# A change to a kernel

A Trainium2 kernel in raw Bass. Each change is traced through the code before it is run; then its result is given, and at the end why.

## The inputs

From the reference program:

~~~python
kernel_name = 'mk_gnn_preln_d2_gnn_r64_27f813'
~~~

The reference program's inputs, by name, type and shape:

~~~text
x: float32 [256, 1024]
src: int32 [8448]
dst: int32 [8448]
edge_weight: float32 [8448]
L0_gnn_W_hh: float32 [2048, 1024]
L0_gnn_b_hh: float32 [1024]
L0_gnn_W_oo: float32 [2048, 1024]
L0_gnn_b_oo: float32 [1024]
L0_gnn_W_ho: float32 [2048, 1024]
L0_gnn_b_ho: float32 [1024]
L0_gnn_W_a: float32 [1024, 1]
L0_gnn_b_a: float32 [1]
L0_gnn_W_hn: float32 [2048, 1024]
L0_gnn_b_hn: float32 [1024]
L0_gnn_W_on: float32 [2048, 1024]
L0_gnn_b_on: float32 [1024]
L1_gnn_bias: float32 [1024]
~~~

## The kernel

This version passes the check below. Parts that the changes do not touch are left out, as marked.

~~~python
import concourse.bass as bass
from concourse import mybir
from contextlib import ExitStack
P = 128
N = 256
NT = N // P
D = 1024
KC = D // P
HALF = 512
E = 8448
ET = E // P
NH = 64
OO_TILES = 5
BEFORE_OO = 48
HO = list(range(1 + OO_TILES, ET))
OO = list(range(1, 1 + OO_TILES))
LOT = 3
HH_LOT = 6
def lots():
    end = len(HO) - LOT
    parts = [HO[i:i + LOT] for i in range(0, BEFORE_OO, LOT)] + [OO[:LOT], OO[LOT:]]
    parts += [HO[i:i + LOT] for i in range(BEFORE_OO, end, LOT)] + [HO[end:end + 2], HO[end + 2:]]
    parts.insert(HH_LOT, [0])
    return parts
LOTS = lots()
NLOTS = len(LOTS)
EARLY = list(range(1 + OO_TILES))
ENTRY = [len(EARLY) + sum(map(len, LOTS[:g])) for g in range(NLOTS + 1)]
COUNTED = EARLY + [t for lot in LOTS for t in lot if t > OO_TILES]
NTH = {t: i for i, t in enumerate(COUNTED)}
LTH = {t: i for i, t in enumerate(t for lot in LOTS for t in lot)}
LAST_OO = [OO[-1] in lot for lot in LOTS].index(True)
GATHERED = [t for lot in LOTS for t in lot if t != 0]
PLACE = {t: i for i, t in enumerate(GATHERED)}
WSLOTS = 5
HALVES = 4
NP = 12
NQ = 8
RING = 9
WRING = 6
LRING = 6
SPLIT = 2 * KC
HH = 2 * KC
PLAIN = 3 * KC
JOBS = 4 * KC
PRE_HEAD = 5
PRE = PRE_HEAD + 4
TOPS = SPLIT + HH - PRE + PLAIN
CHUNKS = TOPS + 2 * KC
PACE = [2, 1, 2, 1, 2] * 3 + [1, 1, 2, 2, 1]
JOBS_FROM = 3
JOBS_IN = [0] * JOBS_FROM + PACE + [0] * (NLOTS - JOBS_FROM - len(PACE))
LATE_TOP, LAST_TOP = 5, 6
FREED = len(GATHERED) - NP
LAST_SLOT = [(FREED + n) % NP for n in range(2 * (KC - LAST_TOP))]
ROWS_AT = FREED + len(LAST_SLOT)
ROW_SLOT = ROWS_AT % NP
HN_AT = ROWS_AT + NT
HN_IN_GP = 4
HN_SLOT = [(HN_AT + k) % NP for k in range(HN_IN_GP)]
BREP_AT = HN_AT + HN_IN_GP
BREP_SLOT = BREP_AT % NP
BIASES = 5
LOW0 = 32
NEG = -3.0e38
EPS = 1e-5
TAIL = (0, 1)
FREED_Q = len(GATHERED) - NQ
LATE_TILES, LAST_TILES, HN_TILES = 56, 61, 62
# ... lines 70 to 72 left out
def uses_before(q):
    gone = q - WSLOTS
    if gone < SPLIT:
        return gone + 1
    return gone + PRE + 1 if gone < TOPS else TOPS + PRE + (gone - TOPS) // 2 + 1
def gnn_block(nc, x, edge_ids, edge_w, weights, bias_rows, w_a, b_a, l1_bias, out):
    f32, f32r, bf16, i32 = mybir.dt.float32, mybir.dt.float32r, mybir.dt.bfloat16, mybir.dt.int32
    ALU = mybir.AluOpType
    ACT = mybir.ActivationFunctionType
    AX = mybir.AxisListType
    h_rows = nc.dram_tensor("h_rows", (N, D), f32, kind="Internal").ap()
    p_ho = nc.dram_tensor("p_ho", (N, D), f32, kind="Internal").ap()
    q_ho = nc.dram_tensor("q_ho", (N, D), f32, kind="Internal").ap()
    p_oo = nc.dram_tensor("p_oo", (N, D), f32, kind="Internal").ap()
    q_oo = nc.dram_tensor("q_oo", (N, D), f32, kind="Internal").ap()
    by_tile = lambda t: t.rearrange("(a p) d -> p a d", p=P)
    ctx = ExitStack()
    with ctx:
        sb = lambda name, shape, dt: ctx.enter_context(nc.sbuf_tensor(name, shape, dt))
        pb = lambda name, shape, dt: ctx.enter_context(nc.psum_tensor(name, shape, dt))
        sem = lambda name: ctx.enter_context(nc.semaphore(name))
        def shared(*makes):
            with ExitStack() as part:
                return [part.enter_context(nc.sbuf_tensor(*m)) for m in makes]
        _, hsT = shared(("t_low", [P, 2, NT, D], f32), ("hsT", [P, 2, KC, P], f32))
        x1, AT, Wd, h2, h2T = shared(("x1", [P, NT, D], f32), ("AT", [P, NT, N], f32), ("Wd", [P, NT, N], f32),
                                     ("h2", [P, NT, N], f32), ("h2T", [P, NT, N], f32))
        T = sb("T", [P, 3, NT, D], f32)
        W = sb("W", [P, WSLOTS, D], f32)
# ... lines 102 to 104 left out
        _, inv, off, Z, Ex, zT = shared(("gq_low", [P, FREED_Q % NQ, D], f32), ("inv", [P, NT, N], f32),
                                           ("off", [P, NT, N], f32), ("Z", [P, NT, N], f32), ("Ex", [P, NT, N], f32),
                                           ("zT", [P, KC, NH], f32))
        Gq = sb("Gq", [P, NQ, D], f32)
        RW = sb("RW", [P, WRING, 2, N], f32r)
        _, pre_l = shared(("rl_low", [P, D], f32), ("pre_l", [P, 2, D], f32))
        RL = sb("RL", [P, LRING, 2, N], f32r)
        xs, h = shared(("xs", [P, NT, D], f32), ("h", [P, NT, D], f32))
        _, hs = shared(("gp_low", [P, NP - 2, D], f32), ("hs", [P, 2, D], f32))
# ... lines 114 to 127 left out
        sel = sb("sel", [LOW0 + 32, BIASES], f32)
        ident = sb("ident", [P, P], f32)
        iota = sb("iota", [P, N], f32)
        zero = sb("zero", [P, HALF], bf16)
# ... lines 132 to 157 left out
        A = sb("A", [P, NT, N], f32)
# ... lines 159 to 161 left out
        psG = pb("psG", [P, 4, HALF], f32)
        psB = pb("psB", [P, 2, HALF], f32)
        psA = pb("psA", [P, NT, N], f32)
        psW = pb("psW", [P, NT, N], f32)
        lower, upper = slice(0, NH), slice(NH, P)
        psC = psB[:, 0, :].rearrange("p (c n) -> p c n", n=N)
        psF = psB[:, 1, :].rearrange("p (c n) -> p c n", n=N)
        psS = psB[:, 0, N:N + 2 * 6]
        whole = lambda ps: ps[:, :, :].rearrange("p c n -> p (c n)")
        hT_banks = [psB[:, 0, :], psB[:, 1, :], whole(psA), whole(psW)]
        s_x = [sem(f"x_in{t}") for t in range(NT)]
        s_ids, s_ew, s_wa, s_small = map(sem, ("ids_in", "ew_in", "wa_in", "small_in"))
# ... lines 174 to 199 left out
        s_AT, s_ATc, s_up = sem("AT_made"), sem("AT_copied"), [sem("update_made0"), sem("update_made1")]
        s_Wd, s_st2, s_sd2, s_nb2, s_h2 = sem("Wd_copied"), sem("var2"), sem("std2"), sem("norm2"), sem("h2_made")
        s_h2T, s_h2Tc, s_y, s_o, s_out = sem("h2T_made"), sem("h2T_copied"), sem("y_made"), sem("out_ready"), sem("out_stored")
        s_var, s_sd, s_nb = sem("var1"), sem("std1"), sem("norm1")
# ... lines 204 to 209 left out
        ALL_JOBS = SPLIT + HH + JOBS
# ... lines 211 to 215 left out
            def load(q):
                row = (q if q < SPLIT else q + PRE) * P
                sp.dma_start(W[:, q % WSLOTS, :], weights[row:row + P, :]).then_inc(s_w[q % WSLOTS], 16)
# ... lines 219 to 239 left out
            def load_top(k):
                for q in range(TOPS + 2 * k, TOPS + 2 * k + 2):
                    sp.wait_ge(s_wused, uses_before(q))
                    load(q)
            def load_last(n):
                sp.wait_ge(s_used, FREED + n + 1)
                row = (TOPS + PRE + 2 * LAST_TOP + n) * P
                sp.dma_start(top_w[n], weights[row:row + P, :]).then_inc(s_top[n], 16)
            def load_hn(k):
                if k < HN_IN_GP:
                    sp.wait_ge(s_used, HN_AT + k + 1)
                else:
                    sp.wait_ge(s_wused, uses_before(TOPS + 2 * LAST_TOP + k - HN_IN_GP))
                sp.dma_start(hn_w[k], weights[(CHUNKS + PRE + k) * P:(CHUNKS + PRE + k + 1) * P, :]
                             ).then_inc(s_hn[k], 16)
# ... lines 255 to 283 left out
        def _(pool):
            nc.gpsimd.memset(epst[:, :], EPS).then_inc(s_eps, 1)
            nc.gpsimd.memset(minus[:, :], -1.0)
            nc.gpsimd.memset(unit[:, :], 1.0)
            nc.gpsimd.memset(ident[:, :], 0.0).then_inc(s_pool, 1)
            nc.gpsimd.memset(sel[:, :], 0.0).then_inc(s_pool, 1)
            nc.gpsimd.memset(brow[:, :], 0.0).then_inc(s_pool, 1)
            nc.gpsimd.memset(zero[:, :], 0.0)
            nc.gpsimd.iota(iota[:, :], pattern=[[1, N]], base=0, channel_multiplier=0,
                           allow_small_or_imprecise_dtypes=True)
            pool.wait_ge(s_pool, 3)
            nc.gpsimd.affine_select(out=ident[:, :], in_=ident[:, :], compare_op=ALU.not_equal, fill=1.0, base=0,
                                    pattern=[[-1, P]], channel_multiplier=1)
            nc.gpsimd.affine_select(out=sel[:, :], in_=sel[:, :], compare_op=ALU.not_equal, fill=1.0, base=0,
# ... lines 298 to 344 left out
        def _(act):
# ... lines 346 to 355 left out
            def high(q):
                act.wait_ge(s_w[q % WSLOTS], 16 * (q // WSLOTS + 1))
                if q >= HALVES:
                    act.wait_ge(s_wused, q - HALVES + 1)
                nc.scalar.copy(Wh[:, q % HALVES, :], W[:, q % WSLOTS, :]).then_inc(s_hi, 1)
            def highs(q0, q1):
                for q in range(q0, q1):
                    high(q)
            def evac_even(unit):
                for t in range(NT):
                    if t == 0:
                        act.wait_ge(s_half, unit + 1)
                    else:
                        act.wait_ge(s_wused, (unit + 1) * KC)
                    nc.scalar.copy(T[:, unit, t, 0:HALF], psG[:, 2 * t, :]).then_inc(s_evac, 1)
                    act.wait_ge(s_evac, 2 * unit + t + 1)
                    act.wait_ge(s_evd, 2 * unit + t + 1)
                    act.dma_start(by_tile((p_ho, q_ho)[unit])[:, t, :], T[:, unit, t, :]).then_inc(s_tab[unit], 16)
            def evac(jobs, table):
                act.wait_ge(s_wused, jobs)
                for b in range(2 * NT):
                    nc.scalar.copy(T[:, table, b // 2, b % 2 * HALF:(b % 2 + 1) * HALF], psG[:, b, :]
                                   ).then_inc(s_evac, 1)
            def store(copied, table, dram, stored):
                act.wait_ge(s_evac, copied)
                act.dma_start(by_tile(dram), T[:, table, :, :]).then_inc(stored, 16)
# ... lines 382 to 400 left out
            for r in range(4):
                highs(KC + 4 + r, KC + 5 + r)
                act.wait_ge(s_hsT, r + 1)
                nc.scalar.copy(hsT[:, r // 2, 4 * (r % 2):4 * (r % 2) + 4, :],
                               psB[:, r % 2, :].rearrange("p (k e) -> p k e", e=P)).then_inc(s_hsTc, 1)
            evac_even(1)
            for n, row in enumerate((2, 3, 2)):
                nc.scalar.copy(selk[:, n * NH:(n + 1) * NH], sel[:, row:row + 1].broadcast_to((LOW0 + 32, NH))
                               ).then_inc(s_selk, 1)
            def weight_products(first, tiles):
                for i, t in enumerate(tiles):
                    w = NTH[t]
                    act.wait_ge(s_ohs, first + i + 1)
                    if w >= WRING:
                        act.wait_ge(s_counted, w - WRING + 1)
                    for half, val in enumerate((ewh, ewl)):
                        last = nc.scalar.activation(RW[:, w % WRING, half, :], ohs[:, (first + i) % RING, :].bitcast(f32),
                                                    ACT.Copy, scale=val[:, t:t + 1].bitcast(f32))
                    last.then_inc(s_wprod, 1)
            def logit_product(g, i, half, val):
                n = LTH[LOTS[g][i]]
                if half == 0 and n >= LRING:
                    act.wait_ge(s_placed, n - LRING + 1)
                elif half == 0:
                    act.wait_ge(s_wused, SPLIT + PRE_HEAD)
                return nc.scalar.activation(RL[:, n % LRING, half, :], ohs[:, (ENTRY[g] + i) % RING, :].bitcast(f32),
                                            ACT.Copy, scale=val[:, g % 2, i:i + 1])
# ... lines 428 to 444 left out
            def guard_counts():
                act.wait_ge(s_counted, ET)
                act.wait_ge(s_sum, FREED_Q + 1)
                nc.scalar.activation(inv[:, :, :], psC, ACT.Relu, bias=minus[:, 0:1]).then_inc(s_cm, 1)
                nc.scalar.activation(off[:, :, :], psC, ACT.Relu, bias=unit[:, 0:1], scale=-1.0).then_inc(s_cm, 1)
                act.wait_ge(s_cm, 2)
                nc.scalar.activation(off[:, :, :], off[:, :, :], ACT.Identity, bias=bar[:, 0:1], scale=NEG).then_inc(s_cm, 1)
            def lot_weights(g):
                if LOTS[g][0] > OO_TILES:
                    weight_products(ENTRY[g], LOTS[g])
# ... lines 455 to 489 left out
            act.wait_ge(s_counted, ET)
            nc.scalar.copy(Wd[:, :, :], psW[:, :, :]).then_inc(s_Wd, 1)
            for c in range(NT):
                act.wait_ge(s_ed, c + 1)
                nc.scalar.activation(Ex[:, c, :], Z[:, c, :], ACT.Exp, bias=nm[:, 1, c:c + 1]).then_inc(s_ex, 1)
                nc.scalar.activation(fall[:, c:c + 1], ed[:, c:c + 1], ACT.Exp).then_inc(s_fall, 1)
                if c == 0:
                    act.wait_ge(s_AT, 1)
                    nc.scalar.copy(AT[:, :, 0:P], psB[:, 1, 0:N].rearrange("p (j n) -> p j n", n=P)).then_inc(s_ATc, 1)
            nc.scalar.activation(warm[:, :], epst[:, :], ACT.Sqrt)
            act.wait_ge(s_zT, 1)
            nc.scalar.copy(zT[:, :, :], whole(psW).rearrange("p (k n) -> p k n", n=NH)).then_inc(s_zTc, 1)
            for n, t in enumerate(TAIL):
                act.wait_ge(s_st2, n + 1)
# ... lines 504 to 508 left out
            for n, t in enumerate(TAIL):
                act.wait_ge(s_h2T, n + 1)
                nc.scalar.copy(h2T[:, :, t * P:(t + 1) * P], psB[:, t, 0:N].rearrange("p (j n) -> p j n", n=P)
                               ).then_inc(s_h2Tc, 1)
        @block.vector
        def _(dve):
            steps = [0]
            def mark(ins):
                steps[0] += 1
                ins.then_inc(s_v, 1)
                return steps[0]
            def chain(ins):
                dve.wait_ge(s_v, mark(ins))
            def half_stats(t, b):
                chain(nc.vector.bn_stats(st[:, t, b, :], xs[:, t, b * HALF:(b + 1) * HALF]))
            def variance(t):
                nc.vector.bn_aggr(mv[:, t, :], st[:, t, :, :].rearrange("p b s -> p (b s)")).then_inc(s_var, 1)
            def norm(t):
                dve.wait_ge(s_sd, t + 1)
                chain(nc.vector.reciprocal(rs[:, t:t + 1], sd[:, t:t + 1]))
                nc.vector.scalar_tensor_tensor(out=nb[:, t:t + 1], in0=mv[:, t, 0:1], scalar=-1.0, in1=rs[:, t:t + 1],
                                               op0=ALU.mult, op1=ALU.mult).then_inc(s_nb, 1)
# ... lines 531 to 540 left out
            def low(q):
                dve.wait_ge(s_hi, q + 1)
                nc.vector.tensor_tensor(Wl[:, q % HALVES, :], W[:, q % WSLOTS, :], Wh[:, q % HALVES, :].bitcast(f32),
                                        ALU.subtract).then_inc(s_lo, 1)
# ... lines 545 to 555 left out
            def evac_odd(unit):
                for t in range(NT):
                    if t == 0:
                        dve.wait_ge(s_half, unit + 1)
                    else:
                        dve.wait_ge(s_wused, (unit + 1) * KC)
                    nc.vector.tensor_copy(T[:, unit, t, HALF:D], psG[:, 2 * t + 1, :]).then_inc(s_evd, 1)
# ... lines 563 to 572 left out
            def onehot(n, tile):
                if RING <= n < RING + len(EARLY):
                    dve.wait_ge(s_counted, n + 1 - RING)
                elif n >= RING:
                    dve.wait_ge(s_placed, n + 1 - RING - len(EARLY))
                nc.vector.tensor_scalar(ohs[:, n % RING, :], iota[:, :], idf[:, tile, 0:1], None, ALU.is_equal
                                        ).then_inc(s_ohs, 1)
                nc.vector.tensor_scalar(ohd[:, n % RING, :], iota[:, :], idf[:, tile, 1:2], None, ALU.is_equal
                                        ).then_inc(s_ohd, 1)
            def total(i):
                dve.wait_ge(s_gp[i % NP], 16 * (i // NP + 1))
                dve.wait_ge(s_gq[i % NQ], 16 * (i // NQ + 1))
                nc.vector.tensor_tensor(Gp[:, i % NP, :], Gp[:, i % NP, :], Gq[:, i % NQ, :], ALU.add).then_inc(s_sum, 1)
            def logit(i, col):
                dve.wait_ge(s_sum, i + 1)
                nc.vector.scalar_tensor_tensor(out=Gp[:, i % NP, :], in0=Gp[:, i % NP, :], scalar=0.0, in1=wa[:, :],
                                               op0=ALU.max, op1=ALU.mult, accum_out=col).then_inc(s_used, 1)
            def hh_logit(col):
                dve.wait_ge(s_hhc, 2)
                rows = T[:, 2, 0, :]
                nc.vector.scalar_tensor_tensor(out=rows, in0=rows, scalar=0.0, in1=wa[:, :], op0=ALU.max, op1=ALU.mult,
                                               accum_out=col).then_inc(s_hh, 1)
            def lot_onehots(g, k0, k1):
                if g < NLOTS:
                    for k in range(k0, min(k1, len(LOTS[g]))):
                        onehot(ENTRY[g] + k, LOTS[g][k])
            def lot_start(g):
                if g < NLOTS and LOTS[g][0]:
                    total(PLACE[LOTS[g][0]])
# ... lines 602 to 617 left out
            def few_counts():
                dve.wait_ge(s_few, 2)
                dve.wait_ge(s_wused, SPLIT + 2)
                chain(nc.vector.tensor_scalar(inv_few[:, :, :, :], few[:, :, :, :], 1.0, None, ALU.max))
                chain(nc.vector.reciprocal(inv_few[:, :, :, :], inv_few[:, :, :, :]))
                chain(nc.vector.tensor_scalar(off_few[:, :, :, :], few[:, :, :, :], 0.5, NEG, ALU.is_lt, ALU.mult))
                chain(nc.vector.tensor_scalar(off_few[:, :, :, :], off_few[:, :, :, :], bar[:, 0:1], None, ALU.add))
            def few_max():
                dve.wait_ge(s_Lfew, 2)
                chain(nc.vector.tensor_tensor(L_few[:, :, :, :], L_few[:, :, :, :], inv_few[:, :, :, :], ALU.mult))
                for c in range(NT):
                    last = mark(nc.vector.tensor_tensor_reduce(out=L_few[:, :, c, :], in0=L_few[:, :, c, :],
                                                               in1=off_few[:, :, c, :], scale=1.0, scalar=NEG, op0=ALU.add,
                                                               op1=ALU.max, accum_out=mx[:, 0, c:c + 1]))
                dve.wait_ge(s_v, last)
                nc.vector.tensor_scalar(nm[:, 0, :], mx[:, 0, :], -1.0, None, ALU.mult).then_inc(s_ef, 1)
            def few_sums():
                dve.wait_ge(s_exf, NT)
                chain(nc.vector.tensor_tensor(L_few[:, :, :, :], L_few[:, :, :, :], few[:, :, :, :], ALU.mult))
                chain(nc.vector.tensor_tensor(A[:, :, :], L_few[:, 0, :, :], L_few[:, 1, :, :], ALU.add))
# ... lines 638 to 650 left out
            def inverse(c, c0, c1):
                chain(nc.vector.reciprocal(inv[:, c, c0:c1], inv[:, c, c0:c1]))
            def exp_in(c):
                chain(nc.vector.tensor_tensor(Z[:, c, :], psA[:, c, :], inv[:, c, :], ALU.mult))
                chain(nc.vector.tensor_tensor_reduce(out=Z[:, c, :], in0=Z[:, c, :], in1=off[:, c, :], scale=1.0,
                                                     scalar=mx[:, 0, c:c + 1], op0=ALU.add, op1=ALU.max,
                                                     accum_out=mx[:, 1, c:c + 1]))
                nc.vector.tensor_scalar(nm[:, 1, c:c + 1], mx[:, 1, c:c + 1], -1.0, None, ALU.mult)
                nc.vector.tensor_tensor(ed[:, c:c + 1], mx[:, 0, c:c + 1], mx[:, 1, c:c + 1], ALU.subtract).then_inc(s_ed, 1)
            def alphas(c):
                dve.wait_ge(s_ex, c + 1)
                chain(nc.vector.tensor_tensor(Ex[:, c, :], Ex[:, c, :], psC[:, c, :], ALU.mult))
                dve.wait_ge(s_fall, c + 1)
                chain(nc.vector.scalar_tensor_tensor(out=A[:, c, :], in0=A[:, c, :], scalar=fall[:, c:c + 1],
                                                     in1=Ex[:, c, :], op0=ALU.mult, op1=ALU.add,
                                                     accum_out=den[:, c:c + 1]))
                chain(nc.vector.tensor_scalar(den[:, c:c + 1], den[:, c:c + 1], 0.5, None, ALU.max))
                chain(nc.vector.reciprocal(den[:, c:c + 1], den[:, c:c + 1]))
                nc.vector.tensor_scalar(A[:, c, :], A[:, c, :], den[:, c:c + 1], None, ALU.mult).then_inc(s_alpha, 1)
# ... lines 670 to 679 left out
            dve.wait_ge(s_AT, 2)
            nc.vector.tensor_copy(AT[:, :, P:N], psB[:, 1, N:2 * N].rearrange("p (j n) -> p j n", n=P)).then_inc(s_ATd, 1)
            dve.wait_ge(s_xlo, 16 * 4)
            def new_rows(t, half):
                cols = slice(half * HALF, (half + 1) * HALF)
                dve.wait_ge(s_up[t], half + 1)
                chain(nc.vector.scalar_tensor_tensor(out=x1[:, t, cols], in0=psG[:, 2 * t + half, :], scalar=0.0,
                                                     in1=x1[:, t, cols], op0=ALU.max, op1=ALU.add))
            def rows_stats(t, half):
                return nc.vector.bn_stats(st[:, t, half, :], x1[:, t, half * HALF:(half + 1) * HALF])
            def norm2(n, t):
                dve.wait_ge(s_sd2, n + 1)
                chain(nc.vector.reciprocal(rs[:, t:t + 1], sd[:, t:t + 1]))
                nc.vector.scalar_tensor_tensor(out=nb[:, t:t + 1], in0=mv[:, t, 0:1], scalar=-1.0,
                                               in1=rs[:, t:t + 1], op0=ALU.mult, op1=ALU.mult).then_inc(s_nb2, 1)
# ... lines 695 to 709 left out
            for n, t in enumerate(TAIL):
                dve.wait_ge(s_y, n + 1)
                nc.vector.tensor_tensor(x1[:, t, 0:N], x1[:, t, 0:N], (psW, psA)[t][:, 0, :], ALU.add).then_inc(s_o, 1)
        @block.tensor
        def _(pe):
            pe.wait_ge(s_const, 1)
            for t in range(NT):
                pe.wait_ge(s_h, t + 1)
                for b in range(4):
                    for i in range(2):
                        k = 2 * b + i
                        last = nc.tensor.transpose(hT_banks[b][:, (2 * i + t) * P:(2 * i + t + 1) * P],
                                                   h[:, t, k * P:(k + 1) * P], ident[:, :])
                    if t == NT - 1:
                        last.then_inc(s_hT, 1)
            def clear(bank):
                nc.tensor.matmul(bank, zero[:, 0:P], zero[:, :], start=True, stop=False, skip_group_check=True)
            def free(bank, unit):
                if unit < 2:
                    pe.wait_ge(s_evd if bank % 2 else s_evac, 2 * unit + bank // 2 + 1)
                else:
                    pe.wait_ge(s_evac, 4 * unit - 4 + bank + 1)
            def split_chunk(q, k, opened):
                pe.wait_ge(s_lo, q + 1)
                s = q % HALVES
                for t in range(NT):
                    cols = slice(t * P, (t + 1) * P)
                    for n, (lhs, rhs) in enumerate(((hTh, Wh), (hTh, Wl), (hTl, Wh))):
                        for half in range(2):
                            ins = nc.tensor.matmul(psG[:, 2 * t + half, :], lhs[:, k, cols],
                                                   rhs[:, s, half * HALF:(half + 1) * HALF],
                                                   start=not opened and k == 0 and n == 0,
                                                   stop=k == KC - 1 and n == 2, skip_group_check=True)
                    if k == KC - 1 and t == 0:
                        ins.then_inc(s_half, 1)
                ins.then_inc(s_wused, 1)
            def bias(row, rows, bank, unit):
                for half in range(2):
                    free(bank + half, unit)
                    nc.tensor.matmul(psG[rows, bank + half, :],
                                     selr[:, row:row + 1].broadcast_to((LOW0 + 32, rows.stop - rows.start)),
                                     biases[:, half * HALF:(half + 1) * HALF], start=True, stop=False,
                                     skip_group_check=True)
            everyone = slice(0, P)
            for k in range(KC):
                if k % 2 == 0:
                    pe.wait_ge(s_hTl, k // 2 + 1)
                split_chunk(k, k, False)
                if k == 4:
                    pe.wait_ge(s_hTf, 4)
                    clear(whole(psW))
                    clear(whole(psA))
            pe.wait_ge(s_bl, 1)
            pe.wait_ge(s_bh, 2)
            bias(0, everyone, 0, 0)
            bias(0, everyone, 2, 0)
            for k in range(KC):
                split_chunk(KC + k, k, True)
                r = k
                if r < 4:
                    if r % 2 == 0:
                        pe.wait_ge(s_hg[r // 2], 16)
                    if r >= 2:
                        pe.wait_ge(s_hsTc, r - 1)
                    for q in range(4):
                        kk = 4 * (r % 2) + q
                        last = nc.tensor.transpose(psB[:, r % 2, q * P:(q + 1) * P],
                                                   hs[:, r // 2, kk * P:(kk + 1) * P], ident[:, :])
                    last.then_inc(s_hsT, 1)
            def chunk_in(q):
                pe.wait_ge(s_w[q % WSLOTS], 16 * (q // WSLOTS + 1))
            def place(maps, bank, slot):
                for c in range(NT):
                    for m in maps:
                        ins = nc.tensor.matmul(bank[:, c, :], ohd[:, slot, c * P:(c + 1) * P], m,
                                               start=False, stop=False, skip_group_check=True)
                return ins
            def count(first, tiles):
                for i, t in enumerate(tiles):
                    slot, w = (first + i) % RING, NTH[t]
                    pe.wait_ge(s_ohs, first + i + 1)
                    pe.wait_ge(s_ohd, first + i + 1)
                    if t == HO[0]:
                        pe.wait_ge(s_few, 2)
                        clear(psB[:, 0, :])
                    if t > OO_TILES:
                        place([ohs[:, slot, :]], psC, slot)
                    pe.wait_ge(s_wprod, w + 1)
                    place([RW[:, w % WRING, half, :] for half in range(2)], psW, slot).then_inc(s_counted, 1)
            def early_counts():
                clear(psB[:, 1, :])
                clear(psB[:, 0, :])
                pe.wait_ge(s_ohs, len(EARLY))
                pe.wait_ge(s_ohd, len(EARLY))
                for n, t in enumerate(EARLY):
                    last = place([ohs[:, n % RING, :]], psF if t == 0 else psC, n % RING)
                    if t in (0, OO[-1]):
                        last.then_inc(s_fewc, 1)
            def lot_count(g):
                if g < NLOTS and LOTS[g][0] > OO_TILES:
                    count(ENTRY[g], LOTS[g])
            def lot_place(g):
                for i, t in enumerate(LOTS[g]):
                    n = LTH[t]
                    if t == 0:
                        pe.wait_ge(s_few, 1)
                        clear(psB[:, 1, :])
                    elif t == 1:
                        pe.wait_ge(s_Lfew, 1)
                        clear(psB[:, 1, :])
                    bank = psF if t <= OO_TILES else psA
                    pe.wait_ge(s_lprod, n + 1)
                    place([RL[:, n % LRING, half, :] for half in range(2)], bank, (ENTRY[g] + i) % RING
                          ).then_inc(s_placed, 1)
            pe.wait_ge(s_hsTc, 4)
            early_counts()
            bias(1, everyone, 0, 1)
            for c in range(2):
                for k in range(KC):
                    n = c * KC + k
                    q = SPLIT + n - PRE
                    if n < PRE:
                        pe.wait_ge(s_pre[n], 16)
                    else:
                        chunk_in(q)
                    rows = pre[n] if n < PRE else W[:, q % WSLOTS, :]
                    for half in range(2):
                        last = nc.tensor.matmul(psG[:, half, :], hsT[:, c, k, :], rows[:, half * HALF:(half + 1) * HALF],
                                                start=False, stop=c == 1 and k == KC - 1, skip_group_check=True)
                    last.then_inc(s_wused, 1)
                    i = n - 2
                    if 0 <= i < len(EARLY):
                        count(i, EARLY[i:i + 1])
                    elif i == 6:
                        lot_count(0)
                    elif i == 8:
                        lot_count(1)
                    elif i == 9:
                        lot_place(0)
            def job(j):
                u, k = divmod(j, KC)
                if u < 3:
                    q = SPLIT + HH - PRE + j
                    s = q % WSLOTS
                    chunk_in(q)
                    if u == 0 and k == 0:
                        pe.wait_ge(s_hhc, 2)
                        free(2, 1)
                        free(3, 1)
                    if u == 1 and k == 0:
                        for t in range(NT):
                            bias(4, everyone, 2 * t, 2)
                    for t in range(NT):
                        for half in range(2):
                            if u > 1 and k == 0:
                                free(2 * t + half, 1 + u)
                            last = nc.tensor.matmul(psG[:, 2 * t + half, :], hT[:, k, t * P:(t + 1) * P],
                                                    W[:, s, half * HALF:(half + 1) * HALF],
                                                    start=u != 1 and k == 0, stop=k == KC - 1, skip_group_check=True)
                    last.then_inc(s_wused, 1)
                    return
                q = TOPS + 2 * k
                if k == 0:
                    bias(3, everyone, 2, 4)
                    pe.wait_ge(s_selk, 3)
                    for half in range(2):
                        free(half, 4)
                        nc.tensor.matmul(psG[:, half, :], selk[:, half * NH:half * NH + P],
                                         biases[:, half * HALF:(half + 1) * HALF], start=True, stop=False,
                                         skip_group_check=True)
                if k < LAST_TOP:
                    chunk_in(q)
                    on, hn = W[:, q % WSLOTS, :], W[:, (q + 1) % WSLOTS, :]
                else:
                    n = 2 * (k - LAST_TOP)
                    pe.wait_ge(s_top[n], 16)
                    on, hn = top_w[n], top_w[n + 1]
                for half in range(2):
                    nc.tensor.matmul(psG[:, 2 + half, :], hT[:, k, P:N], on[:, half * HALF:(half + 1) * HALF],
                                     start=False, stop=False, skip_group_check=True)
                if k < LAST_TOP:
                    chunk_in(q + 1)
                else:
                    pe.wait_ge(s_top[n + 1], 16)
                for half in range(2):
                    cols = slice(half * HALF, (half + 1) * HALF)
                    nc.tensor.matmul(psG[(lower, upper)[half], half, :], hT[:, k, 0:NH], hn[:, cols],
                                     start=False, stop=False, skip_group_check=True)
                    last = nc.tensor.matmul(psG[(upper, lower)[half], half, :], hT[:, k, NH:P], on[:, cols],
                                            start=False, stop=False, skip_group_check=True)
                last.then_inc(s_wused, 1)
            pe.wait_ge(s_hTf, 4)
            jobs = iter(range(JOBS))
            for g in range(1, NLOTS):
                for _ in range(JOBS_IN[g]):
                    job(next(jobs))
                if g < NLOTS - 2:
                    lot_count(g + 1)
                if g == NLOTS - 3:
                    lot_count(g + 2)
                lot_place(g)
            for j in jobs:
                job(j)
            def turned(c):
                pe.wait_ge(s_alpha, c + 1)
                for j in range(NT):
                    ins = nc.tensor.transpose(psB[:, 1, c * N + j * P:c * N + (j + 1) * P], A[:, c, j * P:(j + 1) * P],
                                              ident[:, :])
                ins.then_inc(s_AT, 1)
            def sums(k):
                for j in range(NT):
                    ins = nc.tensor.matmul(whole(psW)[:, k * NH:(k + 1) * NH], rows_h[:, j, k * P:(k + 1) * P],
                                           AT[:, j, 0:NH], start=j == 0, stop=j == NT - 1, skip_group_check=True)
                return ins
            def far_rows(half):
                for j in range(NT):
                    ins = nc.tensor.matmul(psG[:, 2 + half, :], AT[:, j, P:N], T[:, 2, j, half * HALF:(half + 1) * HALF],
                                           start=False, stop=j == NT - 1, skip_group_check=True)
                ins.then_inc(s_up[1], 1)
            def hn_rows(half, k):
                return nc.tensor.matmul(psG[(lower, upper)[half], half, :], zT[:, k, :],
                                        hn_w[k][:, half * HALF:(half + 1) * HALF],
                                        start=False, stop=k == KC - 1, skip_group_check=True)
            def on_rows(half, j):
                return nc.tensor.matmul(psG[(upper, lower)[half], half, :], AT[:, j, NH:P],
                                        T[:, 2, j, half * HALF:(half + 1) * HALF],
                                        start=False, stop=j == NT - 1, skip_group_check=True)
            def swapped_stats():
                pe.wait_ge(s_stp, 2)
                nc.tensor.matmul(psS[:, 0:6], ident[:, :], st[:, 0, 0, :], start=True, stop=True, skip_group_check=True)
                nc.tensor.matmul(psS[lower, 6:12], ident[:, upper], st[:, 0, 1, :], start=True, stop=True,
                                 skip_group_check=True)
                nc.tensor.matmul(psS[upper, 6:12], ident[:, lower], st[:, 0, 1, :], start=True, stop=True,
                                 skip_group_check=True).then_inc(s_sts, 1)
            def h2_turned(n, t):
                pe.wait_ge(s_h2, n + 1)
                for j in range(NT):
                    ins = nc.tensor.transpose(psB[:, t, j * P:(j + 1) * P], h2[:, t, j * P:(j + 1) * P], ident[:, :])
                ins.then_inc(s_h2T, 1)
            def second_layer(n, t):
                pe.wait_ge(s_h2Tc, n + 1)
                for j in range(NT):
                    ins = nc.tensor.matmul((psW, psA)[t][:, 0, :], h2T[:, j, t * P:(t + 1) * P], Wd[:, j, :],
                                           start=False, stop=j == NT - 1, skip_group_check=True)
                ins.then_inc(s_y, 1)
            def second_bias(t):
                nc.tensor.matmul((psW, psA)[t][:, 0, :], unit[0:1, 0:1].broadcast_to((1, P)), brep[0:1, 0:N],
                                 start=True, stop=False, skip_group_check=True)
            turned(0)
            pe.wait_ge(s_ATc, 1)
            pe.wait_ge(s_evac, 16)
            pe.wait_ge(s_Wd, 1)
            pe.wait_ge(s_hr, 16)
            for k in range(KC - 1):
                sums(k)
            turned(1)
            sums(KC - 1).then_inc(s_zT, 1)
            pe.wait_ge(s_ATd, 1)
            far_rows(0)
            pe.wait_ge(s_zTc, 1)
            for i in range(KC + NT):
                if i < KC:
                    pe.wait_ge(s_hn[i], 16)
                    last = hn_rows(0, i)
                else:
                    on_rows(1, i - KC)
                if i == KC - 1:
                    last.then_inc(s_up[0], 1)
                last = on_rows(0, i) if i < NT else hn_rows(1, i - NT)
            last.then_inc(s_up[0], 1)
            far_rows(1)
            swapped_stats()
            pe.wait_ge(s_lb, 16)
            for t in TAIL:
                second_bias(t)
            for n, t in enumerate(TAIL):
                h2_turned(n, t)
            for n, t in enumerate(TAIL):
                second_layer(n, t)
def kernel(**inputs):
    import numpy as np
    import concourse.bacc as bacc
    from concourse.bass_utils import run_bass_kernel_spmd
    a = {k: np.asarray(v) for k, v in inputs.items()}
    D_ = 1024
    top = lambda w: a[f"L0_gnn_W_{w}"][:D_]
    bot = lambda w: a[f"L0_gnn_W_{w}"][D_:]
    cols = lambda v: v.reshape(-1, 128).T
    both = np.stack([top("on").reshape(-1, 128, D_), top("hn").reshape(-1, 128, D_)], axis=1).reshape(-1, D_)
    arrays = {
        "x": a["x"],
        "edge_ids": np.ascontiguousarray(np.stack([cols(a["src"]), cols(a["dst"])], axis=2)),
        "edge_w": np.ascontiguousarray(cols(a["edge_weight"])),
        "weights": np.ascontiguousarray(np.concatenate(
            [top("ho"), bot("ho"), top("hh"), bot("hh"), top("oo"), bot("oo"), bot("on"), both, bot("hn")])),
        "bias_rows": np.ascontiguousarray(np.stack([a[f"L0_gnn_b_{w}"] for w in ("ho", "hh", "hn", "on", "oo")])),
        "w_a": np.ascontiguousarray(a["L0_gnn_W_a"].reshape(1, -1)),
        "b_a": a["L0_gnn_b_a"].reshape(1, 1),
        "l1_bias": a["L1_gnn_bias"].reshape(1, -1),
    }
    nc = bacc.Bacc("TRN2", target_bir_lowering=False, num_devices=1)
    aps = [nc.dram_tensor(k, v.shape, mybir.dt.from_np(v.dtype), kind="ExternalInput").ap() for k, v in arrays.items()]
    out = nc.dram_tensor("out", a["x"].shape, mybir.dt.float32, kind="ExternalOutput").ap()
    gnn_block(nc, *aps, out)
    return run_bass_kernel_spmd(nc, [arrays], core_ids=[0]).results[0]["out"]
~~~

## The check

Each version is built for the chip and then run in the instruction-level simulator with its race detector on. The run must end, and the outputs must be finite and agree with the reference within bounds. A version can fail by a data race, a semaphore race, a deadlock, NaN or inf, wrong values, a read of memory that it has not written, or a refusal by the build. The simulator fills memory that was never written with NaN and refuses most reads of bytes that still belong to an earlier tile. The race detector takes semaphore waits and drains, with what follows from them, as order. Queue order serves between TensorE's matmuls and transposes, except in the row-tile case below; on another engine it does not order a compute instruction's write after an earlier compute instruction's read, whatever the distance. It also counts as data races, when nothing orders them, two engines on one PSUM bank and 32-partition quadrant, reads included; two matmuls from different row tiles of one tiling mode into one bank and quadrant; and two Pool instructions in which different Q7 cores both read or both write the same 16 partitions, the cores being counted from each operand's start partition. A wait on an engine's compute instruction covers its earlier compute instructions. Most reads of SBUF or PSUM bytes last written under another tensor's name are refused, padding included.

## Change 1, to the kernel above

~~~diff
--- before.py
+++ after.py
@@ -910,6 +910,10 @@
                 lot_place(g)
             for j in jobs:
                 job(j)
+            def keep_busy(spare, times):
+                for _ in range(times):
+                    nc.tensor.matmul(spare, ident[:, :], ident[:, :], start=True, stop=True,
+                                     skip_group_check=True)
             def turned(c):
                 pe.wait_ge(s_alpha, c + 1)
                 for j in range(NT):
@@ -955,10 +959,12 @@
             def second_bias(t):
                 nc.tensor.matmul((psW, psA)[t][:, 0, :], unit[0:1, 0:1].broadcast_to((1, P)), brep[0:1, 0:N],
                                  start=True, stop=False, skip_group_check=True)
+            pe.wait_ge(s_Wd, 1)
+            keep_busy(psW[:, 0, 0:P], 2)
             turned(0)
+            keep_busy(psW[:, 0, 0:P], 2)
             pe.wait_ge(s_ATc, 1)
             pe.wait_ge(s_evac, 16)
-            pe.wait_ge(s_Wd, 1)
             pe.wait_ge(s_hr, 16)
             for k in range(KC - 1):
                 sums(k)
@@ -982,6 +988,7 @@
             pe.wait_ge(s_lb, 16)
             for t in TAIL:
                 second_bias(t)
+            keep_busy(psB[:, 1, N:N + P], 5)
             for n, t in enumerate(TAIL):
                 h2_turned(n, t)
             for n, t in enumerate(TAIL):
~~~

### Trace

1. The hunks.
- Hunk 1 defines `keep_busy(spare, times)`: fp32 matmuls `ident` × `ident` into `spare` with `start=True, stop=True` and no semaphore.
- Hunk 2 moves `pe.wait_ge(s_Wd, 1)` ahead of `turned(0)` and adds two matmuls into `psW[:, 0, 0:P]` before `turned(0)` and two after it. It touches the psW bank, `ident` and `s_Wd`.
- Hunk 3 adds five matmuls into `psB[:, 1, N:N + P]` (bank psB1, columns 256 to 383, all four quadrants) between `second_bias` and `h2_turned`.

2. Operands. `ident` is [128,128] f32 in SBUF, written by Pool's memset and `affine_select`. TensorE already reads it under that name after `pe.wait_ge(s_const, 1)`. The output is [128,128] fp32 in PSUM, 512 bytes per partition inside one 2 KiB bank. fp32 matmul operands are legal, and `sums` uses the same dtype with `AT`. No new space is allocated.

3. Can the moved wait deadlock? `s_Wd` is incremented on ScalarE by `nc.scalar.copy(Wd[:, :, :], psW[:, :, :]).then_inc(s_Wd, 1)`, after `act.wait_ge(s_counted, ET)`.
- The 66 `s_counted` increments (6 from EARLY plus 60 from HO) all come from `count`, which TensorE issues before this point.
- ScalarE's wait on `s_AT`, which needs `turned(0)`, comes after the Wd copy, at `c == 0` of the following loop.
- The wait that opens `turned(0)` is `s_alpha >= 1`. `alphas(0)` needs `s_ex >= 1`, which ScalarE increments after the Wd copy in its queue. So `turned(0)` already depended on ScalarE passing that copy, and the moved wait adds no cycle.
- `s_Wd` has one increment and one wait at value 1, so no different increment can meet the wait.

4. psW in hunk 2: is the overwrite ordered after its readers?
- The counts in psW are read by the Wd copy, and the new wait covers its completion before the first `keep_busy`.
- The earlier use as `hT_banks[3]` ended before `clear(whole(psW))`, behind `pe.wait_ge(s_hTf, 4)`.
- During this window VectorE runs `exp_in` on psA and `alphas` on psC (psB0). ScalarE reads psB1 for `AT`. None of these touches psW.
- The next psW read is the `zT` copy after `act.wait_ge(s_zT, 1)`. That increment sits on `sums(7)`, later on TensorE, so it covers all four new matmuls.

5. psW values. `sums(k)` writes columns 64k to 64k+63, with `start=j == 0`.
- k=0 overwrites columns 0 to 63 and k=1 overwrites 64 to 127, which removes the identity left there. j=1 adds on the bits that j=0 just set.
- k=4 covers columns 256 to 319 and k=7 covers 448 to 511, both as before.
- All of these are full 128-row matmuls, ordered by the queue.
- `turned(0)` writes psB1, and its bits are not touched by a clear in the psW bank. The values are unchanged.

6. psB1 in hunk 3: who read it earlier?
- ScalarE read columns 0 to 255, covered by `pe.wait_ge(s_ATc, 1)`.
- VectorE read columns 256 to 511 in `tensor_copy(AT[:, :, P:N], psB[:, 1, N:2 * N]...)`, covered by `pe.wait_ge(s_ATd, 1)` before `far_rows(0)`.
- The psF readers came before `turned(0)` overwrote that bank.
- Both printed waits precede the new matmuls, so the overwrite follows the reads.

7. Is another engine on psB1 at the same time? The Trainium skill (PSUM — Partial Sum Buffer) states that two engines collide on one bank and quadrant even at disjoint columns.
- `psS = psB[:, 0, N:N + 12]` is in bank psB0. VectorE reading it after `s_sts` does not meet psB1.
- `new_rows` reads the psG banks.
- ScalarE's later reads are `psB[:, 0, 0:N]` after `s_h2T >= 1` and `psB[:, 1, 0:N]` after `s_h2T >= 2`. Both increments sit on transposes issued after the five matmuls, so the waits cover them.
- VectorE lines 695 to 709 and ScalarE lines 504 to 508 are left out. The printed lines show no psB1 access in this window.

8. Do the cleared bits hurt an open group? `second_bias(t)` opens groups in psW and psA, which `second_layer` continues with `start=False`. The new `start=True` matmuls clear bits in psB1 only, so both groups keep theirs. `h2_turned(1, 1)` then transposes into psB1 columns 0 to 255, and columns 256 to 383 are not read again. Whatever the builder sets on those transposes, the new matmuls can only leave the bits of columns 0 to 255 clear, which means overwrite.

9. Row tiles among neighbours. The preceding `second_bias(1)` is a one-row matmul into psA, a different bank from psB1. The half-output `hn_rows` and `on_rows` matmuls target psG. No two row tiles share a bank with the new writes.

10. Weighing. No race, cycle or value change follows from the printed lines. The riskiest new access is the write into psB1 columns 256 to 383, closed by `pe.wait_ge(s_ATd, 1)` and by psS lying in psB0. Next is the psW overwrite, closed by the moved `pe.wait_ge(s_Wd, 1)`. The forecast is a pass.

Verdict before the run: it passes the check (chance of passing: 90 in 100).

### Result

The version passed the check. It also gave the right result on a Trainium2 chip.

## Why change 1 passed

A near version failed with a data race:

~~~text
PsumBankConflict: PSUM bank conflict (core 0): Activation READ(psB) and the earlier PE WRITE(psB) both use PSUM bank 5, partitions 0-31, and nothing orders them: the earlier instruction is PE instruction #1087 and engine Activation is only synchronized with PE instructions through #1085.
Prior Instruction I-3821 :  PE Matmult out=[dt.float32@psB_set+768:[[1024, 128], [1, 128]]] in=[dt.float32@ident_set:[[128, 128], [1, 128]], dt.float32@ident_set:[[128, 128], [1, 128]]] start_tensor_calc=True stop_tensor_calc=True tile_size=(128, 128) tile_position=(0, 0) 
[cut]
~~~

From that version to this one:

~~~diff
--- before.py
+++ after.py
@@ -911,7 +911,7 @@
             for j in jobs:
                 job(j)
-            def keep_busy(times):
+            def keep_busy(spare, times):
                 for _ in range(times):
-                    nc.tensor.matmul(psB[:, 1, N:N + P], ident[:, :], ident[:, :], start=True, stop=True,
+                    nc.tensor.matmul(spare, ident[:, :], ident[:, :], start=True, stop=True,
                                      skip_group_check=True)
             def turned(c):
@@ -960,10 +960,10 @@
                 nc.tensor.matmul((psW, psA)[t][:, 0, :], unit[0:1, 0:1].broadcast_to((1, P)), brep[0:1, 0:N],
                                  start=True, stop=False, skip_group_check=True)
-            keep_busy(2)
+            pe.wait_ge(s_Wd, 1)
+            keep_busy(psW[:, 0, 0:P], 2)
             turned(0)
-            keep_busy(2)
+            keep_busy(psW[:, 0, 0:P], 2)
             pe.wait_ge(s_ATc, 1)
             pe.wait_ge(s_evac, 16)
-            pe.wait_ge(s_Wd, 1)
             pe.wait_ge(s_hr, 16)
             for k in range(KC - 1):
@@ -989,5 +989,5 @@
             for t in TAIL:
                 second_bias(t)
-            keep_busy(5)
+            keep_busy(psB[:, 1, N:N + P], 5)
             for n, t in enumerate(TAIL):
                 h2_turned(n, t)
~~~

The deciding rule is the bank rule. The Trainium skill (PSUM — Partial Sum Buffer) states that two engines may not use one bank and quadrant at once, even at disjoint columns, and the message applies the same rule.

The weak place is the pair of filler matmuls right after `turned(0)`. `s_AT` is incremented on the last transpose of `turned(0)`, and ScalarE then reads `psB[:, 1, 0:N]` after `act.wait_ge(s_AT, 1)`. That wait covers nothing that TensorE issues later.

The near version sent that pair into `psB[:, 1, N:N + P]`, the same bank. The message's offset 768 is 512 + 256, the start of that slice. ScalarE is synchronized through #1085 and the write is #1087, two instructions later, which fits the second matmul of `keep_busy(2)` after `turned(0)`. The message is cut before naming the read; the only printed ScalarE read of that bank between `turned(0)` and the `s_h2T` waits is the `AT[:, :, 0:P]` copy.

This version aims both early pairs at `psW[:, 0, 0:P]`. Moving `pe.wait_ge(s_Wd, 1)` ahead of them orders them after ScalarE's `Wd` copy, and the next reader of psW waits on `s_zT`, incremented on the later `sums(KC - 1)`. The five matmuls that still write `psB[:, 1, N:N + P]` follow `s_ATc` and `s_ATd`, and the `s_h2T` waits cover them.

The trace in hindsight. The forecast was right. Step 4 decided it: the psW writes follow `s_Wd`, while ScalarE's `AT` read in that window lies in psB's second bank. Steps 6 and 7 closed the five later matmuls. Step 10 ranked those five as riskiest; the near run shows the danger was the pair after `turned(0)`. Step 4 mislabels the contents of psW as counts: `count` accumulates the `RW` weight products there, and the counts go to psC; its ordering argument holds. Step 7 rested on left-out VectorE and ScalarE lines, step 4's `s_hTf` and psF remarks in step 6 on increments and reads that are not printed, and step 8 on unknown transpose flags. The pass in the check and the right result on the chip settle these for this version.

To carry over: when filler matmuls are added to keep TensorE busy, check the whole PSUM bank they write, on every 32-partition quadrant they touch, not only their columns: any ScalarE or VectorE access to that bank and quadrant must be ordered against them, for example by preceding them through a wait or by waiting on an increment that sits on the last of them or on a later TensorE matmul or transpose.
